# Two cross-attention layers, each followed by a mixture-of-experts block

A Trainium2 kernel in raw Bass, and a series of changes to it. Each change is traced through the code, then its result is given.

Each layer's attention runs as 23 software-pipelined steps. TensorE computes scores, from which VectorE takes row maxima in `tops`, and then transposed scores, which ScalarE exponentiates into the eight slots of `PT`. PSUM is one tensor of eight banks: transposed scores rotate through banks 3 to 5, and scores, projections, transposes and routing use banks named in small tables. Between the layers, tokens are sorted by expert through DRAM slots and pass through 22 tiles of `up`, squared ReLU and `down`; after layer 1 every token gets gated expert outputs. Every engine has its own instruction stream, and only counting semaphores such as `s_top`, `b_done`, `v_sb` and `oh_rdy` order one engine's write against another's read.

## The inputs

The reference program's inputs, by name, type and shape:

~~~text
x: float32 [8, 128, 128]
ctx_768: float32 [8, 128, 96]
L0_xattn_Wq: float32 [128, 128]
L0_xattn_bq: float32 [128]
L0_xattn_Wkv: float32 [256, 96]
L0_xattn_bkv: float32 [256]
L0_xattn_Wo: float32 [128, 128]
L0_xattn_bo: float32 [128]
L0_ffn_router_w: float32 [8, 128]
L0_ffn_expert_fc: float32 [8, 128, 512]
L0_ffn_expert_proj: float32 [8, 128, 512]
L1_xattn_Wq: float32 [128, 128]
L1_xattn_bq: float32 [128]
L1_xattn_Wk: float32 [96, 128]
L1_xattn_bk: float32 [128]
L1_xattn_Wv: float32 [96, 128]
L1_xattn_bv: float32 [128]
L1_xattn_Wo: float32 [128, 128]
L1_xattn_bo: float32 [128]
L1_ffn_Wg: float32 [128, 8]
L1_ffn_bg: float32 [8]
L1_ffn_W1: float32 [8, 128, 256]
L1_ffn_b1: float32 [8, 256]
L1_ffn_W2: float32 [8, 256, 128]
L1_ffn_b2: float32 [8, 128]
~~~

## The kernel

This version passes the check below. Parts that the changes do not touch are left out, as marked.

~~~python
import concourse.bass as bass
from concourse import mybir
from contextlib import ExitStack
import math
B, L, D = 8, 128, 128
M, DC = 128, 96
H, DH = 16, 8
E = 8
F0, F1 = 4 * D, 2 * D
N = B * L
P = 128
C0, C1 = F0 // P, F1 // P
HB = B // 2
HT = (N // 2 + E * (P - 1)) // P
TILES = 2 * HT
XS_PARTS = [(0, 2), (2, 6), (6, HT)]
SCALE = float(DH) ** -0.5
CLAMP = 10000.0 / SCALE
TEMP = 5.0
LAG = 4
YR = 4
VLAG = LAG + 1
STEPS = 2 * B + LAG + 3
PTR = 8
TRR = 4
FLOOR = 2.0 ** -96
FLOOR_SHIFT = -CLAMP + 96 * math.log(2.0) / SCALE
GATE_EPS = 1e-9
LN_EPS = 1e-5
A_COLS = dict(wk=512, wv=128, bk=4, bv=1, bq=4, wq=512)
R_COLS = dict(wo0=128, bo0=128, rw=8, wk=512, wv=128, wq=512, bq=4, bk=4, bv=1, wo1=128, bo1=128,
              wg=8, bg=8)
A_FIRST = 512 + 128 + 4 + 1
def columns(sizes):
    at, out = 0, {}
    for name, n in sizes.items():
        out[name] = (at, at + n)
        at += n
    return out, at
A_AT, A_N = columns(A_COLS)
R_AT, R_N = columns(R_COLS)
def build(nc, x_in, ctx_in, wa_in, wr_in, fc_in, proj_in, w1_in, w2_in, b2_in, out):
    fp32, bf16, i32 = mybir.dt.float32, mybir.dt.bfloat16, mybir.dt.int32
    ALU, ACT, AX = mybir.AluOpType, mybir.ActivationFunctionType, mybir.AxisListType.X
    AXY = mybir.AxisListType.XY
    slots_x = [nc.dram_tensor(f"slots_x{h}", (HT * P, D), fp32, kind="Internal").ap() for h in range(2)]
    slots_y = [nc.dram_tensor(f"slots_y{h}", (HT * P, D), fp32, kind="Internal").ap() for h in range(2)]
    ctx = ExitStack()
    with ctx:
        def sb(name, shape, dt=fp32):
            return ctx.enter_context(nc.sbuf_tensor(name, shape, dt))
        def sem(name):
            return ctx.enter_context(nc.semaphore(name))
# ... lines 54 to 72 left out
        def wcol(layer, name):
            if layer == 0 and name in A_AT:
                lo, hi = A_AT[name]
                return wa[:, lo:hi]
            lo, hi = R_AT[name + str(layer) if name in ("wo", "bo") else name]
            return wr[:, lo:hi]
# ... lines 79 to 88 left out
        PT = sb("PT", [P, PTR, 512])
# ... lines 90 to 92 left out
        OT = sb("OT", [P, B, L])
# ... lines 94 to 134 left out
        ps = ctx.enter_context(nc.psum_tensor("ps", [P, 8, 512], fp32))
# ... lines 136 to 162 left out
        y_out = [sem(f"y_out{i}") for i in range(YR)]
        moe_added = sem("moe_added")
        gathered = [sem(f"gathered{b}") for b in range(B)]
        CONSTS = 6
        SB = lambda l, j: 4 * B * l + j + 1
        BB = lambda l, b: l * B + b + 1
        y_bank = lambda layer, half: (2, 1 if layer == 0 else 7)[half]
        o_step = lambda b: VLAG + 2 * b + (3 if VLAG % 2 and 2 * b + 8 <= 2 * B else 2)
        Q_STEP = {4: (4,), 5: (5,), 6: (6, 7)}
        QS = lambda layer, i: 4 * layer + i
        FLIP = 2 * (1 - LAG % 2)
        K_BANK = [[0, 1, 2, 3, 4, 5, 6, 3], [0, 2, 1, 2, 3, 4, 5, 6]]
        S_BANK = lambda layer, j: j if layer == 1 and j < 6 else j % 3
        Q_BANK = [[5, 6, 7, 3], [2, 6, 7, 0]]
        V_BANK = [[5, 6], [7, 6]]
        LN_BANK = [[4, 4], [1, 2], [0, None], [0, 6]]
        LG_BANK = (1, 7)
        GT_BANK = (6, 7)
        UP_BANK = ((3, 4), (5, 0))
        DN_BANK = (1, 2)
        ROUTE = 0
        H_BANK, XT_BANK, Y_BANK = (3, 4), 5, 1
        RING = [{}, {}]
        for layer in range(2):
            for n in range(STEPS):
                m = n - LAG
                if layer == 1 and n == 8:
# ... lines 190 to 200 left out
                if layer == 1 and n == 10:
                    RING[1]["guard"] = len(RING[1])
        ring_at = lambda layer, what: 3 + RING[layer][what] % 3
        ring_no = lambda layer, what: len(RING[0]) * layer + RING[layer][what] + 1
        XT_NO = lambda k, half: 2 * k + half + 1 - (k == 3)
        block = ctx.enter_context(nc.Block())
        @block.sync
        def _(sp):
# ... lines 209 to 219 left out
            def shift_rows(layer):
                for b in range(B):
                    sp.wait_ge(m_sb, BB(layer, b))
                    sp.dma_start(q4[DH:P:32, :, L * b:L * b + L], mT[:, b % TRR, :]).then_inc(t_row[b % TRR], 16)
                    if layer == 1 and b >= 1:
                        expert_weights(b - 1)
            def expert_weights(e):
                sp.dma_start(w1[:, e, :], w1_in[:, e, :]).then_inc(s_w12[e], 16)
                sp.dma_start(w2[:, e], w2_in[:, e]).then_inc(s_w12[e], 16)
# ... lines 229 to 246 left out
        def _(pool):
            count = [0]
            def link(ins):
                count[0] += 1
                ins.then_inc(pool_chain, 1)
                pool.wait_ge(pool_chain, count[0])
# ... lines 253 to 265 left out
            link(nc.gpsimd.affine_select(out=before[:], in_=ones_bf[:], pattern=[[1, P]], compare_op=ALU.is_gt,
                                         fill=0.0, base=0, channel_multiplier=-1))
            def rsqrt(k, half):
                pool.wait_ge(ln_var, 2 * k + half + 1)
                sl = slice(4 * half, 4 * half + 4)
                nc.gpsimd.tensor_tensor(rstd[:, sl], ve[:, sl], minus_half[:, sl], ALU.pow).then_inc(ln_rstd, 1)
            def add_bo(layer, half):
                pool.wait_ge(s_wr, 16)
                pool.wait_ge(ln_norm, 4 * layer + half + 1)
                sl = slice(4 * half, 4 * half + 4)
                nc.gpsimd.tensor_tensor(xr[:, sl, :], xr[:, sl, :],
                                        wcol(layer, "bo").unsqueeze(1).to_broadcast([P, 4, D]),
                                        ALU.add).then_inc(bo_added, 1)
# ... lines 279 to 283 left out
            def scatter(h):
                pool.wait_ge(slot_rdy, h + 1)
                pool.wait_ge(ln_norm, 3 + h)
                for b in range(HB * h, HB * h + HB):
                    pool.indirect_dma_start(slots_x[h], bass.IndirectOffsetOnAxis(slot_i[:, b:b + 1], 0),
                                            xn[:, b, :], None).then_inc(scattered[h], 16)
            def gather(h):
                for i in range(YR):
                    pool.wait_ge(y_out[i], 16 * ((HT * (h + 1) + YR - 1 - i) // YR))
                for b in range(HB * h, HB * h + HB):
                    pool.indirect_dma_start(yg[:, b, :], None, slots_y[h],
                                            bass.IndirectOffsetOnAxis(slot_i[:, b:b + 1], 0)).then_inc(gathered[b], 16)
            pool.wait_ge(s_zero, 32)
            scatter(0)
            rsqrt(1, 1)
            scatter(1)
            pool.wait_ge(scattered[1], 16 * HB)
            for i, (lo, hi) in enumerate(XS_PARTS):
                pool.dma_start(xs[:, HT + lo:HT + hi, :],
                               slots_x[1].rearrange("(t p) d -> p t d", p=P)[:, lo:hi, :]).then_inc(xs_in[1][i], 16)
            gather(0)
            for b in range(HB):
                pool.wait_ge(gathered[b], 16)
                ins = nc.gpsimd.tensor_tensor(xr[:, b, :], xr[:, b, :], yg[:, b, :], ALU.add)
            ins.then_inc(moe_added, 1)
            rsqrt(2, 0)
            gather(1)
            for j in range(4 * B):
                if j == 2:
                    rsqrt(2, 1)
                if j == 6:
                    add_bo(1, 0)
                if j == 10:
                    add_bo(1, 1)
                if j == 4 * B - 6:
                    rsqrt(3, 0)
                pool.wait_ge(b_done, ring_no(1, ("st", j)))
                nc.gpsimd.tensor_scalar(PT[:, j % PTR, :], PT[:, j % PTR, :], 1.0, FLOOR, ALU.min, ALU.max).then_inc(p_clamp, 1)
            rsqrt(3, 1)
        @block.scalar
        def _(act):
            act.dma_start(xr[:], x_in.rearrange("(b t) d -> t b d", t=L)).then_inc(s_x, 16)
            count = [0]
            def link(ins):
                count[0] += 1
                ins.then_inc(act_chain, 1)
                act.wait_ge(act_chain, count[0])
            def ln_evac(k, half):
                act.wait_ge(ln_tr, 2 * k + half + 1)
                if k == 1 and half == 0:
                    act.wait_ge(q_ps, 8)
                if k == 2:
                    act.wait_ge(lg_ps, half + 1)
                if k == 3 and half == 0:
                    act.wait_ge(q_ps, 16)
                nc.scalar.activation(xT[:, 512 * half:512 * half + 512], ps[:, LN_BANK[k][half], :],
                                     ACT.Copy).then_inc(ln_xT, 1)
            def ln_evac_ring():
                act.wait_ge(ln_tr, 6)
                act.wait_ge(lg_ps, 2)
                nc.scalar.activation(xT[:, 512:1024], ps[:, ring_at(1, "ln"), :], ACT.Copy).then_inc(b_done, 1)
            def keys_evac(layer, i):
                act.wait_ge(k_ps, 8 * layer + i + 1)
                half, k = divmod(i, 4)
                nc.scalar.activation(k4[:, k, 512 * half:512 * half + 512], ps[:, K_BANK[layer][i], :], ACT.Identity,
                                     bias=bk4[:, layer, k:k + 1],
                                     accum_out=qk_sums[:, i:i + 1] if layer else None).then_inc(k_sb, 1)
            def values_evac(half):
                act.wait_ge(v_ps, 2 + half + 1)
                src = ps[:, V_BANK[1][half], :].rearrange("p (q g x) -> p q g x", g=4, x=16)
                dst = vaug[:].rearrange("p b (c j g) x -> p (b c) j g x", c=2, j=2)
                for j in range(2):
                    ins = nc.scalar.activation(dst[:, 8 * half:8 * half + 8, j, :, 8 * j:8 * j + 8],
                                               src[:, :, :, 8 * j:8 * j + 8], ACT.Copy)
                ins.then_inc(v_sb, 1)
            def queries_evac(layer, i):
                act.wait_ge(q_ps, 8 * layer + i + 1)
                half, k = divmod(i, 4)
                nc.scalar.activation(q4[:, k, 512 * half:512 * half + 512], ps[:, Q_BANK[layer][i], :], ACT.Identity,
                                     bias=wcol(layer, "bq")[:, k:k + 1],
                                     accum_out=qk_sums[:, 8 + i:9 + i] if layer else None).then_inc(q_sb, 1)
            def queries_evac_ring(layer, i):
                act.wait_ge(q_ps, 8 * layer + i + 1)
                nc.scalar.activation(q4[:, i % 4, 512:1024], ps[:, ring_at(layer, ("q", i)), :], ACT.Identity,
                                     bias=wcol(layer, "bq")[:, i % 4:i % 4 + 1],
                                     accum_out=qk_sums[:, 8 + i:9 + i] if layer else None).then_inc(b_done, 1)
            def guard_evac():
                act.wait_ge(guard_tot, 1)
                nc.scalar.activation(gsb[:], ps[:, ring_at(1, "guard"), 0:B + 1], ACT.Copy).then_inc(b_done, 1)
            def attention(layer):
                def exp(j):
                    act.wait_ge(st_ps, SB(layer, j))
                    if SB(layer, j) > PTR:
                        act.wait_ge(o_ps, SB(layer, j) - PTR)
                    nc.scalar.activation(PT[:, j % PTR, :], ps[:, ring_at(layer, ("st", j)), :], ACT.Exp,
                                         scale=SCALE).then_inc(b_done, 1)
                def top_evac(b):
                    act.wait_ge(m_ps, BB(layer, b))
                    if BB(layer, b) > TRR:
                        act.wait_ge(t_row[b % TRR], 16 * ((BB(layer, b) - 1) // TRR))
                    nc.scalar.activation(mT[:, b % TRR, :], ps[0:H, 7, 384:512], ACT.Copy).then_inc(m_sb, 1)
                def o_evac(b):
                    act.wait_ge(o_ps, SB(layer, 4 * b + 3))
                    if layer * B + b >= 2:
                        act.wait_ge(t_ps, layer * B + b - 1)
                    nc.scalar.activation(osb[:, b % 2, :], ps[:, 6, 0:256], ACT.Copy).then_inc(o_sb, 1)
                for n in range(STEPS):
                    m = n - LAG
                    if layer == 1 and n == 8:
                        for i in range(4, 8):
                            queries_evac_ring(1, i)
                    if 0 <= m < 2 * B:
                        exp(2 * m)
                    if n % 2 == 0 and 2 <= n <= 2 * B:
                        top_evac(n // 2 - 1)
                    if 0 <= m < 2 * B:
                        exp(2 * m + 1)
                    if layer == 0 and n < 2:
                        keys_evac(0, 4 + 2 * n)
                        keys_evac(0, 5 + 2 * n)
                    if layer == 0 and n == 2:
                        ln_evac(0, 1)
                    if layer == 0:
                        for i in Q_STEP.get(n, ()):
                            queries_evac_ring(0, i)
                    if layer == 1 and n == 7:
                        ln_evac_ring()
                    if layer == 1 and n == 10:
                        guard_evac()
                    b, last = divmod(n - VLAG, 2)
                    if last and 0 <= b < B:
                        o_evac(b)
                    if layer == 0 and n == 17:
                        ln_evac(1, 0)
                    if layer == 0 and n == 16:
                        keys_evac(1, 0)
                    if layer == 0 and 18 <= n <= 20:
                        keys_evac(1, n - 17)
                    if layer == 1 and n == 19:
                        ln_evac(3, 0)
                    if layer == 1 and n == 21:
                        gate_exp(0)
            def gate_exp(half):
                act.wait_ge(lg1_sub, half + 1)
                sl = slice(4 * half, 4 * half + 4)
                nc.scalar.activation(pr[:, sl, :], lg[:, sl, :], ACT.Exp, scale=1.0 / TEMP).then_inc(lg1_exp, 1)
            act.wait_ge(s_wa, 16)
            act.wait_ge(dve_const, 1)
            for i in range(4):
                keys_evac(0, i)
            ln_evac(0, 0)
            for i in range(4):
                queries_evac(0, i)
            attention(0)
            def fc_copy(t):
                expert = act.value_load(eid[0:1, t:t + 1], min_val=0, max_val=E - 1)
                if t >= 2:
                    act.wait_ge(h_ps, t - 1)
                nc.scalar.activation(fcb[:, t % 2, :], fc[:, bass.ds(expert, 1), :].rearrange("p a f -> p (a f)"),
                                     ACT.Copy).then_inc(fc_rdy, 1)
            keys_evac(1, 4)
            keys_evac(1, 5)
            keys_evac(1, 6)
            keys_evac(1, 7)
            act.wait_ge(eid_rdy, 1)
            act.wait_ge(s_fc, 32)
            fc_copy(0)
            ln_evac(1, 1)
            fc_copy(1)
            values_evac(0)
            values_evac(1)
            for t in range(TILES):
                act.wait_ge(h_ps, t + 1)
                if t >= 2:
                    act.wait_ge(h_sq, t - 1)
                nc.scalar.activation(hr[:, t % 2, :], ps[:, H_BANK[t % 2], :], ACT.Relu).then_inc(h_relu, 1)
                if t + 2 == HT:
                    act.wait_ge(eid_rdy, 2)
                if t + 2 < TILES:
                    fc_copy(t + 2)
                if t == 20:
                    ln_evac(2, 0)
                if t == 21:
                    queries_evac(1, 0)
# ... lines 468 to 471 left out
            def gates_evac(half):
                act.wait_ge(gT_ps, half + 1)
                nc.scalar.activation(gT[:, 4 * half:4 * half + 4, :].rearrange("p b l -> p (b l)"),
                                     ps[0:E, GT_BANK[half], :], ACT.Copy).then_inc(gT_sb, 1)
# ... lines 476 to 493 left out
        def _(dve):
            count = [0]
            def link(ins):
                count[0] += 1
                ins.then_inc(dve_chain, 1)
                dve.wait_ge(dve_chain, count[0])
# ... lines 500 to 519 left out
            def v_evac(half):
                dve.wait_ge(v_ps, half + 1)
                src = ps[:, V_BANK[0][half], :].rearrange("p (q g x) -> p q g x", g=4, x=16)
                dst = vaug[:].rearrange("p b (c j g) x -> p (b c) j g x", c=2, j=2)
                for j in range(2):
                    ins = nc.vector.tensor_copy(dst[:, 8 * half:8 * half + 8, j, :, 8 * j:8 * j + 8],
                                                src[:, :, :, 8 * j:8 * j + 8])
                ins.then_inc(v_sb, 1)
            def attention(layer):
                def tops(j):
                    dve.wait_ge(s_ps, SB(layer, j))
                    b, g = divmod(j, 4)
                    nc.vector.tensor_reduce(mx[:, b, 4 * g:4 * g + 4], ps[:, S_BANK(layer, j), :].rearrange("p (k m) -> p k m", m=M),
                                            axis=AX, op=ALU.max).then_inc(s_top, 1)
                def clip_tops(b):
                    dve.wait_ge(s_top, SB(layer, 4 * b + 3))
                    link(nc.vector.tensor_scalar(mx[:, b, :], mx[:, b, :], -CLAMP, CLAMP, ALU.max, ALU.min))
                    nc.vector.tensor_scalar(mx[:, b, :], mx[:, b, :], FLOOR_SHIFT, None, ALU.max).then_inc(top_clip, 1)
                def norm(b):
                    dve.wait_ge(t_ps, BB(layer, b))
                    t = ps[:, 7, 0:256].rearrange("p (q x) -> p q x", x=32)
                    link(nc.vector.reciprocal(rc[:, b % 2, :].rearrange("p (q j) -> p q j", j=2), t[:, :, 16:18]))
                    if layer * B + b >= 2:
                        dve.wait_ge(a_ps, layer * B + b - 1)
                    nc.vector.tensor_tensor(
# ... lines 545 to 548 left out
                def ot(b):
                    dve.wait_ge(a_ps, BB(layer, b))
                    ins = nc.vector.tensor_scalar(OT[:, b, :], ps[:, 7, 256:384], wcol(layer, "bv"), None, ALU.add)
                    ins.then_inc(ot_sb, 1)
                def guarded(half):
                    dve.wait_ge(ot_sb, BB(1, 4 * half + 3))
                    sl = slice(4 * half, 4 * half + 4)
                    nc.vector.copy_predicated(OT[:, sl, :], nan_any[:, 0:1].unsqueeze(2).to_broadcast([P, 4, L]),
                                              vmean[:, sl].unsqueeze(2).to_broadcast([P, 4, L])).then_inc(ot_guarded, 1)
# ... lines 558 to 610 left out
            def guard_count():
                dve.wait_ge(b_done, ring_no(1, ("q", 7)))
                link(nc.vector.tensor_tensor(tn2[:], qk_sums[:], qk_sums[:], ALU.not_equal))
                nc.vector.tensor_reduce(nan_rows[:], tn2[:], axis=AX, op=ALU.add).then_inc(guard_cnt, 1)
            def guard_means():
                dve.wait_ge(b_done, ring_no(1, "guard"))
                nc.vector.tensor_scalar(vmean[:], gsb[:, 0:B], 1.0 / M, wcol(1, "bv"), ALU.mult, ALU.add).then_inc(nan_known, 1)
                nc.vector.tensor_scalar(nan_any[:], gsb[:, B:B + 1], 0.5, None, ALU.is_gt).then_inc(nan_known, 1)
                dve.wait_ge(nan_known, 2)
            def moe_add():
                for b in range(HB, B):
                    dve.wait_ge(gathered[b], 16)
                    ins = nc.vector.tensor_tensor(xr[:, b, :], xr[:, b, :], yg[:, b, :], ALU.add)
                link(ins)
# ... lines 625 to 645 left out
            def gate_tops(half):
                sl = slice(4 * half, 4 * half + 4)
                link(first_max(pr, m1, oh2, sl))
                link(nc.vector.scalar_tensor_tensor(p2[:, sl, :], oh2[:, sl, :], -2.0, pr[:, sl, :], ALU.mult, ALU.add))
                link(first_max(p2, m2, gates, sl))
            def gate_values(half):
# ... lines 652 to 657 left out
                nc.vector.tensor_tensor(gates[:, sl, :], gates[:, sl, :], gsum[:, sl].unsqueeze(2).to_broadcast([P, 4, E]),
                                        ALU.mult).then_inc(gates_rdy, 1)
            def choose(h):
                bs = slice(HB * h, HB * h + HB)
                dve.wait_ge(lg_ps, h + 1)
                link(nc.vector.tensor_copy(lg[:, bs, :], ps[:, ROUTE, 0:E * HB].rearrange("p (b e) -> p b e", e=E)))
                first_max(lg, m1, oh, bs).then_inc(oh_rdy, 1)
            def place_tiles_of_experts(h):
                dve.wait_ge(cum_ps, h + 1)
                link(nc.vector.tensor_scalar(tiles_i[:, h, :], ps[:, ROUTE, 96:104], float(P - 1), None, ALU.add))
                link(nc.vector.tensor_scalar(tiles_i[:, h, :], tiles_i[:, h, :], 7, None, ALU.logical_shift_right))
                link(nc.vector.tensor_copy(tiles_f[:, h, :], tiles_i[:, h, :]))
                link(nc.vector.tensor_tensor(upsel[:, h], upto[:], tiles_f[:, h, :].unsqueeze(1).to_broadcast([P, E, E]), ALU.mult))
            def place_bases(h):
                link(nc.vector.tensor_reduce(ends[:, h, :], upsel[:, h], axis=AX, op=ALU.add))
                link(nc.vector.tensor_tensor(base[:, h, :], ends[:, h, :], tiles_f[:, h, :], ALU.subtract))
                link(nc.vector.tensor_scalar(base[:, h, :], base[:, h, :], float(P), None, ALU.mult))
            def place_slots(h):
                bs = slice(HB * h, HB * h + HB)
                link(nc.vector.tensor_tensor(oh2[:, bs, :], ps[:, ROUTE, 64:96].rearrange("p (b e) -> p b e", e=E),
                                             base[:, h, :].unsqueeze(1).to_broadcast([P, HB, E]), ALU.add))
                link(nc.vector.tensor_tensor(oh2[:, bs, :], oh2[:, bs, :], oh[:, bs, :], ALU.mult))
                link(nc.vector.tensor_reduce(slot_f[:, bs], oh2[:, bs, :], axis=AX, op=ALU.add))
                nc.vector.tensor_copy(slot_i[:, bs], slot_f[:, bs]).then_inc(slot_rdy, 1)
            def place_experts(h):
                link(nc.vector.tensor_tensor(cmp[:, h], ends[:, h, :].unsqueeze(1).to_broadcast([P, HT, E]),
                                             tile_no[:].unsqueeze(2).to_broadcast([P, HT, E]), ALU.is_le))
                ts = slice(HT * h, HT * h + HT)
                link(nc.vector.tensor_reduce(eid_f[:, ts], cmp[:, h], axis=AX, op=ALU.add))
                nc.vector.tensor_scalar(eid[:, ts], eid_f[:, ts], float(E - 1), None, ALU.min).then_inc(eid_rdy, 1)
            def place(h):
                place_tiles_of_experts(h)
                place_bases(h)
                place_slots(h)
            link(nc.vector.memset(vaug[:], 0.0))
            va = vaug[:].rearrange("p b (c j g) x -> p (b c) j g x", c=2, j=2)
# ... lines 694 to 699 left out
            dve.wait_ge(s_x, 16)
            ln_stats(0, 0)
            ln_stats(0, 1)
            dve.wait_ge(s_wa, 16)
            dve.wait_ge(s_ctx, 16)
            ln_normalise(0, 0)
            ln_normalise(0, 1)
            nc.vector.tensor_reduce(ctxsum[:], ctxT[:].rearrange("p (b m) -> p b m", m=M), axis=AX,
                                    op=ALU.add).then_inc(guard_in, 1)
            dve.wait_ge(s_wr, 16)
            nc.vector.tensor_scalar(bk4[:, 1, :], wcol(1, "bk"), shift_row[:, 0:1], None, ALU.subtract).then_inc(dve_const, 1)
            attention(0)
            def xsT_evac(t):
                dve.wait_ge(xsT_ps, t + 1)
                if t >= 2:
                    dve.wait_ge(h_ps, t - 1)
                nc.vector.tensor_copy(xsT[:, t % 2, :], ps[:, XT_BANK, 0:P]).then_inc(xsT_sb, 1)
            def y_evac(t):
                dve.wait_ge(yt_ps, t + 1)
                if t >= YR:
                    dve.wait_ge(y_out[t % YR], 16 * (t // YR))
                nc.vector.tensor_copy(ys[:, t % YR, :], ps[:, Y_BANK, 0:D]).then_inc(yt_sb, 1)
            xsT_evac(0)
            choose(1)
            for t in range(TILES):
                if t + 1 < TILES:
                    xsT_evac(t + 1)
                dve.wait_ge(h_relu, t + 1)
                if t >= 2:
                    dve.wait_ge(yt_ps, t - 1)
                nc.vector.tensor_tensor(h2[:, t % 2, :], hr[:, t % 2, :], hr[:, t % 2, :], ALU.mult).then_inc(h_sq, 1)
                if t >= 1:
                    y_evac(t - 1)
                if t == 1:
                    place_tiles_of_experts(1)
                if t == 2:
                    place_bases(1)
                if t == 3:
                    place_slots(1)
                if t == 4:
                    place_experts(1)
                if t == 17:
                    dve.wait_ge(moe_added, 1)
                    ln_stats(2, 0)
                if t == 18:
                    ln_normalise(2, 0)
            y_evac(TILES - 1)
            attention(1)
            for idx in range(2 * E):
                half, e = divmod(idx, E)
                dve.wait_ge(gates_rdy, half + 1)
                dve.wait_ge(dn_ps, idx + 1)
# ... lines 752 to 773 left out
        def _(pe):
            mm = nc.tensor.matmul
            def k_proj(layer, i):
                half, k = divmod(i, 4)
                mm(ps[:, K_BANK[layer][i], :], wcol(layer, "wk")[0:DC, P * k:P * k + P],
                   ctxT[:, 512 * half:512 * half + 512], start=True, stop=True).then_inc(k_ps, 1)
            def v_proj(layer, half):
                for i in range(4):
                    b = 4 * half + i
                    ins = mm(ps[:, V_BANK[layer][half], 128 * i:128 * i + 128], ctxT[:, M * b:M * b + M],
                             wcol(layer, "wv")[0:DC, :], start=True, stop=True)
                ins.then_inc(v_ps, 1)
            def ln_transpose(k, half):
                pe.wait_ge(ln_norm, 2 * k + half + 1)
                for i in range(4):
                    ins = nc.tensor.transpose(ps[:, LN_BANK[k][half], 128 * i:128 * i + 128], xn[:, 4 * half + i, :], ident[:])
                ins.then_inc(ln_tr, 1)
            def q_proj(layer, i):
                half, k = divmod(i, 4)
                if k == 0:
                    pe.wait_ge(ln_xT, 4 * layer + half + 1)
                mm(ps[:, Q_BANK[layer][i], :], wcol(layer, "wq")[:, P * k:P * k + P], xT[:, 512 * half:512 * half + 512],
                   start=True, stop=True).then_inc(q_ps, 1)
            def second_half(layer, n):
                if layer == 0 and n == 0:
                    pe.wait_ge(ln_xT, 1)
                    k_proj(0, 4)
                    pe.wait_ge(q_sb, 1)
                    k_proj(0, 5)
                if layer == 0 and n == 1:
                    pe.wait_ge(q_sb, 2)
                    k_proj(0, 6)
                    pe.wait_ge(q_sb, 4)
                    k_proj(0, 7)
                if layer == 0 and n == 2:
                    pe.wait_ge(k_sb, 5)
                    ln_transpose(0, 1)
                    pe.wait_ge(k_sb, 6)
                    v_proj(0, 0)
                if layer == 0 and n == 3:
                    pe.wait_ge(k_sb, 7)
                    v_proj(0, 1)
                if layer == 0:
                    for i in Q_STEP.get(n, ()):
                        query(0, i)
                if layer == 1 and n == 7:
                    pe.wait_ge(b_done, ring_no(1, "ln") - 3)
                    pe.wait_ge(ln_norm, 6)
                    for i in range(4):
                        ins = nc.tensor.transpose(ps[:, ring_at(1, "ln"), 128 * i:128 * i + 128], xn[:, 4 + i, :], ident[:])
                    ins.then_inc(ln_tr, 1)
            def query(layer, i):
                pe.wait_ge(b_done, ring_no(layer, ("q", i)) - 3)
                mm(ps[:, ring_at(layer, ("q", i)), :], wcol(layer, "wq")[:, P * (i - 4):P * (i - 4) + P], xT[:, 512:1024],
                   start=True, stop=True).then_inc(q_ps, 1)
            def second_queries():
                pe.wait_ge(b_done, ring_no(1, "ln"))
                for i in range(4, 8):
                    query(1, i)
            def attention(layer):
                def scores(n):
                    b, u = divmod(n, 2)
                    if u == 0 and b % 4 == 0:
                        pe.wait_ge(k_sb, 8 * layer + b + 4)
                        if b == 4:
                            pe.wait_ge(b_done, ring_no(layer, ("q", 7)))
                        else:
                            pe.wait_ge(q_sb, QS(layer, 4))
                    if layer == 1 and n == 3:
                        pe.wait_ge(s_top, SB(layer, 1))
                    elif n >= (4 if layer else 1):
                        pe.wait_ge(s_top, SB(layer, 2 * n - 2))
                def scores_t(m):
                    b, u = divmod(m, 2)
                    if m == 0 and layer == 0:
                        pe.wait_ge(k_sb, 8)
                        pe.wait_ge(ln_xT, 2)
                        pe.wait_ge(v_sb, 1)
                    if u == 0:
                        pe.wait_ge(t_row[b % TRR], 16 * ((BB(layer, b) - 1) // TRR + 1))
                    if ring_no(layer, ("st", 2 * m + 1)) > 3:
                        pe.wait_ge(b_done, ring_no(layer, ("st", 2 * m + 1)) - 3)
                def score(n, i, k):
                    b, u = divmod(n, 2)
                    r = 32 * (2 * u + i)
                    ins = mm(ps[:, S_BANK(layer, 2 * n + i), P * k:P * k + P], q4[r:r + 32, k, L * b:L * b + L],
                             k4[r:r + 32, k, M * b:M * b + M], start=True, stop=True, tile_position=(r, 0))
                    if k == 3:
                        ins.then_inc(s_ps, 1)
                def score_t(m, i, k):
                    b, u = divmod(m, 2)
                    r = 32 * ((2 * u + i) ^ FLIP)
                    ins = mm(ps[:, ring_at(layer, ("st", 2 * m + i)), P * k:P * k + P], k4[r:r + 32, k, M * b:M * b + M],
                             q4[r:r + 32, k, L * b:L * b + L], start=True, stop=True, tile_position=(r, 0))
                    if k == 3:
                        ins.then_inc(st_ps, 1)
                def top_transpose(b):
                    if layer == 0:
                        pe.wait_ge(s_top, SB(layer, 4 * b + 3))
                    else:
                        pe.wait_ge(top_clip, b + 1)
                    at = b - 4
                    if b == 0:
                        pe.wait_ge(q_sb, QS(layer, 3))
                    if at >= 0:
                        pe.wait_ge(ot_sb, BB(layer, at))
                    elif b > 0:
                        pe.wait_ge(m_sb, BB(layer, b - 1))
                    nc.tensor.transpose(ps[0:H, 7, 384:512], mx[:, b, :], ident[:]).then_inc(m_ps, 1)
                def values(j):
                    b, at = divmod(j, 4)
# ... lines 885 to 890 left out
                    if at == 0:
                        if b % 4 == 0:
                            pe.wait_ge(v_sb, 2 * layer + 2)
                        if b > 0:
                            pe.wait_ge(o_sb, BB(layer, b - 1))
# ... lines 896 to 908 left out
                def a_transpose(b):
                    pe.wait_ge(att_sb, BB(layer, b))
                    nc.tensor.transpose(ps[:, 7, 256:384], att[:, b % 2, :], ident[:]).then_inc(a_ps, 1)
                def out_proj(half):
                    pe.wait_ge(s_wr, 16)
                    pe.wait_ge(s_top, SB(layer, 4 * B - 3 + half))
                    if layer == 0 and half == 1:
                        pe.wait_ge(k_sb, 11)
                    if layer == 0:
                        pe.wait_ge(ot_sb, BB(0, 4 * half + 3))
# ... lines 919 to 924 left out
                for n in range(STEPS):
# ... lines 926 to 939 left out
                    if layer == 1 and n == 10:
# ... lines 941 to 943 left out
                        mm(ps[:, ring_at(1, "guard"), 0:B], wcol(1, "wv")[0:DC, :], ctxsum[:], start=True, stop=True)
                        mm(ps[:, ring_at(1, "guard"), B:B + 1], ones[:], nan_rows[:], start=True, stop=True).then_inc(guard_tot, 1)
                    for b in range(B):
                        if n == o_step(b) + 1:
# ... lines 948 to 959 left out
                    if layer == 0 and n == 16:
                        pe.wait_ge(s_top, SB(0, 4 * B - 1))
                        k_proj(1, 0)
                    if layer == 0 and n == 17:
# ... lines 964 to 968 left out
                    if layer == 0 and n == 19:
                        pe.wait_ge(k_sb, 10)
                        k_proj(1, 3)
                        ranks(0)
                    if layer == 1 and n == 18:
                        pe.wait_ge(s_top, SB(1, 4 * B - 2))
                        ln_transpose(3, 0)
                    if layer == 1 and n == 20:
                        pe.wait_ge(s_top, SB(1, 4 * B - 1))
                        gate_scores(0)
                    if layer == 1 and n == 21:
# ... lines 980 to 1012 left out
            def gates_transpose(half):
                pe.wait_ge(gates_rdy, half + 1)
                for i in range(4):
                    ins = nc.tensor.transpose(ps[0:E, GT_BANK[half], L * i:L * i + L], gates[:, 4 * half + i, :], ident[:])
                ins.then_inc(gT_ps, 1)
            def gated_b2(half):
# ... lines 1019 to 1022 left out
                ins.then_inc(b2_ps, 1)
            def router(h):
                pe.wait_ge(ln_xT, 3 + h)
                if h == 0:
                    pe.wait_ge(k_sb, 9)
                if h == 1:
                    pe.wait_ge(eid_rdy, 1)
                for i in range(HB):
                    b = HB * h + i
                    ins = mm(ps[:, ROUTE, E * i:E * i + E], xT[:, L * b:L * b + L], wcol(0, "rw"), start=True, stop=True)
                ins.then_inc(lg_ps, 1)
            def ranks(h):
                pe.wait_ge(oh_rdy, h + 1)
                mine = oh[:, HB * h:HB * h + HB, :]
                mm(ps[:, ROUTE, 64:96], before[:], mine.rearrange("p b e -> p (b e)"), start=True, stop=False)
                for b in range(HB - 1):
                    mm(ps[:, ROUTE, 64 + E * (b + 1):96].rearrange("p (b e) -> p b e", e=E), ones_bf[:],
                       mine[:, b:b + 1, :].to_broadcast([P, HB - 1 - b, E]), start=False, stop=(b == HB - 2))
                for b in range(HB):
                    ins = mm(ps[:, ROUTE, 96:104], ones_bf[:], mine[:, b, :], start=(b == 0), stop=(b == HB - 1))
                ins.then_inc(cum_ps, 1)
            pe.wait_ge(s_ctx, 16)
            pe.wait_ge(s_wa, 16)
            for i in range(4):
                k_proj(0, i)
            pe.wait_ge(pool_const, CONSTS)
            ln_transpose(0, 0)
            pe.wait_ge(s_wq, 16)
            for i in range(3):
                q_proj(0, i)
            pe.wait_ge(k_sb, 4)
            q_proj(0, 3)
            attention(0)
            for i in range(4, 8):
                k_proj(1, i)
            pe.wait_ge(k_sb, 12)
            ln_transpose(1, 1)
            v_proj(1, 0)
            pe.wait_ge(k_sb, 16)
            def xs_transpose(t):
                for i, (lo, _) in enumerate(XS_PARTS):
                    if t % HT == lo:
                        pe.wait_ge(xs_in[t // HT][i], 16)
                if t >= 1:
                    pe.wait_ge(xsT_sb, t)
                nc.tensor.transpose(ps[:, XT_BANK, 0:P], xs[:, t, :], ident[:]).then_inc(xsT_ps, 1)
            def up(t):
                pe.wait_ge(xsT_sb, t + 1)
                pe.wait_ge(fc_rdy, t + 1)
                if t >= 2:
                    pe.wait_ge(h_relu, t - 1)
                for c in range(C0):
                    ins = mm(ps[:, H_BANK[t % 2], P * c:P * c + P], fcb[:, t % 2, P * c:P * c + P], xsT[:, t % 2, :],
                             start=True, stop=True)
                ins.then_inc(h_ps, 1)
            def down(t):
                expert = pe.value_load(eid[0:1, t:t + 1], min_val=0, max_val=E - 1)
                pe.wait_ge(h_sq, t + 1)
                if t >= 1:
                    pe.wait_ge(yt_sb, t)
                for c in range(C0):
                    ins = mm(ps[:, Y_BANK, 0:D], h2[:, t % 2, P * c:P * c + P],
                             proj[:, bass.ds(expert, 1), c, :].rearrange("p a d -> p (a d)"),
                             start=(c == 0), stop=(c == C0 - 1))
                ins.then_inc(yt_ps, 1)
            xs_transpose(0)
            v_proj(1, 1)
            router(1)
            pe.wait_ge(eid_rdy, 1)
            for t in range(TILES):
                if t + 1 < TILES:
                    xs_transpose(t + 1)
                up(t)
                if t == 1:
                    ranks(1)
                if t == HT:
                    pe.wait_ge(eid_rdy, 2)
                if t >= 1:
                    down(t - 1)
                if t == 20:
                    ln_transpose(2, 0)
                if t == 21:
                    q_proj(1, 0)
                    q_proj(1, 1)
            q_proj(1, 2)
            down(TILES - 1)
            q_proj(1, 3)
# ... lines 1110 to 1127 left out
_OUT = (8, 128, 128)
def kernel(**inputs):
# ... lines 1130 to 1132 left out
    def get(name):
        return np.asarray(inputs[name])
    def rows(a):
        out = np.zeros((P, a.shape[1]), a.dtype)
        out[:a.shape[0]] = a
        return out
    def spaced(a):
        out = np.zeros((a.shape[0], 4, 4, 32), a.dtype)
        out[..., 0:DH] = a.reshape(a.shape[0], 4, 4, DH)
        return out.reshape(a.shape[0], 512)
    def bias4(a):
        out = np.zeros((4, 32, 4), a.dtype)
        out[:, 0:DH, :] = a.reshape(4, 4, DH).transpose(1, 2, 0)
        return out.reshape(P, 4)
    def spread(a):
        return np.broadcast_to(a[None, :], (P, a.shape[0]))
# ... lines 1149 to 1173 left out
    for name, a in arrays.items():
        in_map["in_" + name] = np.ascontiguousarray(a)
        args.append(nc.dram_tensor("in_" + name, in_map["in_" + name].shape, mybir.dt.from_np(in_map["in_" + name].dtype), kind="ExternalInput").ap())
    out = nc.dram_tensor("out", (N, D), mybir.dt.float32, kind="ExternalOutput").ap()
# ... lines 1178 to 1181 left out
~~~

## The check

Each version is built for the chip and then run in the instruction-level simulator with its race detector on. The run must end, and the outputs must be finite and agree with the reference within bounds. A version can fail by a data race (a PSUM bank conflict among them), a semaphore race, a deadlock, NaN or inf, wrong values, a read of memory that it has not written, or a refusal by the build. The simulator fills memory that was never written with NaN and refuses most reads of bytes that still belong to an earlier tile.

## Change 1, to the kernel above

~~~diff
--- before.py
+++ after.py
@@ -839,9 +839,7 @@
                             pe.wait_ge(b_done, ring_no(layer, ("q", 7)))
                         else:
                             pe.wait_ge(q_sb, QS(layer, 4))
-                    if layer == 1 and n == 3:
-                        pe.wait_ge(s_top, SB(layer, 1))
-                    elif n >= (4 if layer else 1):
+                    if n >= 1:
                         pe.wait_ge(s_top, SB(layer, 2 * n - 2))
                 def scores_t(m):
                     b, u = divmod(m, 2)
@@ -849,6 +847,8 @@
                         pe.wait_ge(k_sb, 8)
                         pe.wait_ge(ln_xT, 2)
                         pe.wait_ge(v_sb, 1)
+                    if m == 0 and layer == 1:
+                        pe.wait_ge(v_sb, 4)
                     if u == 0:
                         pe.wait_ge(t_row[b % TRR], 16 * ((BB(layer, b) - 1) // TRR + 1))
                     if ring_no(layer, ("st", 2 * m + 1)) > 3:
~~~

The change makes `scores` wait on `s_top` at `SB(layer, 2 * n - 2)` from step 1 in both layers, and makes layer 1's first `scores_t` wait for `v_sb` at 4. Two things are to be checked: whether `tops` can raise `s_top` to each awaited count without a score issued later, and whether both `values_evac` calls raise `v_sb` to 4 without waiting on `scores_t`.

`tops(j)` waits for `s_ps` at `SB(layer, j)`, and `score` raises that count at `k == 3` of score j, which belongs to step j // 2. Step n now asks for `SB(layer, 2 * n - 2)`, which names the first score of step n - 1. In layer 1, where `SB(1, j)` is 33 + j, steps 1, 2 and 3 ask for 33, 35 and 37, so for scores 0, 2 and 4, each issued one step earlier. Layer 0 already waited from step 1, and layer 1 keeps its counts from step 4 on. The 37 exceeds the former 34, so banks 0 and 1 are read before scores 6 and 7 enter them.

`values_evac(0)` and `values_evac(1)` raise `v_sb` to 3 and 4. Both stand on ACT ahead of its tile loop and wait for `v_ps` 3 and 4 from `v_proj(1, 0)` and `v_proj(1, 1)`, which PE issues before its own loop. `down(21)` waits for `h_sq` 22, DVE raises that after `h_relu` 22, and ACT raises `h_relu` behind both evacuations. The count is therefore 4 before `scores_t(0)` of layer 1 asks.

Verdict: it passes the check.

Result: the version passed the check.

## Change 2, on top of change 1

~~~diff
--- before.py
+++ after.py
@@ -308,14 +308,13 @@
             ins.then_inc(moe_added, 1)
             rsqrt(2, 0)
             gather(1)
+            rsqrt(2, 1)
             for j in range(4 * B):
-                if j == 2:
-                    rsqrt(2, 1)
                 if j == 6:
                     add_bo(1, 0)
                 if j == 10:
                     add_bo(1, 1)
-                if j == 4 * B - 6:
+                if j == 4 * B - 8:
                     rsqrt(3, 0)
                 pool.wait_ge(b_done, ring_no(1, ("st", j)))
                 nc.gpsimd.tensor_scalar(PT[:, j % PTR, :], PT[:, j % PTR, :], 1.0, FLOOR, ALU.min, ALU.max).then_inc(p_clamp, 1)
@@ -709,6 +708,7 @@
             dve.wait_ge(s_wr, 16)
             nc.vector.tensor_scalar(bk4[:, 1, :], wcol(1, "bk"), shift_row[:, 0:1], None, ALU.subtract).then_inc(dve_const, 1)
             attention(0)
+            choose(1)
             def xsT_evac(t):
                 dve.wait_ge(xsT_ps, t + 1)
                 if t >= 2:
@@ -720,7 +720,6 @@
                     dve.wait_ge(y_out[t % YR], 16 * (t // YR))
                 nc.vector.tensor_copy(ys[:, t % YR, :], ps[:, Y_BANK, 0:D]).then_inc(yt_sb, 1)
             xsT_evac(0)
-            choose(1)
             for t in range(TILES):
                 if t + 1 < TILES:
                     xsT_evac(t + 1)
@@ -730,13 +729,13 @@
                 nc.vector.tensor_tensor(h2[:, t % 2, :], hr[:, t % 2, :], hr[:, t % 2, :], ALU.mult).then_inc(h_sq, 1)
                 if t >= 1:
                     y_evac(t - 1)
+                if t == 0:
+                    place_tiles_of_experts(1)
                 if t == 1:
-                    place_tiles_of_experts(1)
+                    place_bases(1)
                 if t == 2:
-                    place_bases(1)
+                    place_slots(1)
                 if t == 3:
-                    place_slots(1)
-                if t == 4:
                     place_experts(1)
                 if t == 17:
                     dve.wait_ge(moe_added, 1)
@@ -839,7 +838,11 @@
                             pe.wait_ge(b_done, ring_no(layer, ("q", 7)))
                         else:
                             pe.wait_ge(q_sb, QS(layer, 4))
-                    if n >= 1:
+                    if layer == 1 and n in (1, 2):
+                        pass
+                    elif layer == 1 and n in (3, 4, 5):
+                        pe.wait_ge(s_top, SB(layer, 2 * n - 5))
+                    elif n >= 1:
                         pe.wait_ge(s_top, SB(layer, 2 * n - 2))
                 def scores_t(m):
                     b, u = divmod(m, 2)
@@ -847,8 +850,6 @@
                         pe.wait_ge(k_sb, 8)
                         pe.wait_ge(ln_xT, 2)
                         pe.wait_ge(v_sb, 1)
-                    if m == 0 and layer == 1:
-                        pe.wait_ge(v_sb, 4)
                     if u == 0:
                         pe.wait_ge(t_row[b % TRR], 16 * ((BB(layer, b) - 1) // TRR + 1))
                     if ring_no(layer, ("st", 2 * m + 1)) > 3:
@@ -1059,6 +1060,8 @@
             ln_transpose(1, 1)
             v_proj(1, 0)
             pe.wait_ge(k_sb, 16)
+            v_proj(1, 1)
+            router(1)
             def xs_transpose(t):
                 for i, (lo, _) in enumerate(XS_PARTS):
                     if t % HT == lo:
@@ -1086,15 +1089,13 @@
                              start=(c == 0), stop=(c == C0 - 1))
                 ins.then_inc(yt_ps, 1)
             xs_transpose(0)
-            v_proj(1, 1)
-            router(1)
             pe.wait_ge(eid_rdy, 1)
             for t in range(TILES):
                 if t + 1 < TILES:
                     xs_transpose(t + 1)
+                if t == 0:
+                    ranks(1)
                 up(t)
-                if t == 1:
-                    ranks(1)
                 if t == HT:
                     pe.wait_ge(eid_rdy, 2)
                 if t >= 1:
~~~

The change gives layer 1 its own early `s_top` waits in `scores`, drops the `v_sb` wait, and moves `v_proj(1, 1)`, `router(1)`, `choose(1)`, `ranks(1)`, the placement and two `rsqrt` calls earlier. Two things are to be checked: whether `tops` has read each `S_BANK` bank before it is rewritten in steps 3 to 5, and whether `rsqrt(2, 1)` gets `ln_var` before any `p_clamp` increment.

`S_BANK` puts layer 1's scores 0 to 5 in banks 0 to 5 and later ones in bank j % 3. Step 3 writes scores 6 and 7 to banks 0 and 1 after `s_top` `SB(1, 1)` = 34, which counts `tops(0)` and `tops(1)`. Step 4 writes scores 8 and 9 to banks 2 and 0, and its wait is `SB(1, 3)` = 36.

Bank 2 last held score 2, and `tops(2)` is inside that count. Bank 0 holds score 6, whose reader `tops(6)` raises `s_top` to 39. So DVE may start `tops(6)` on bank 0 once score 6 is done, while PE, content with 36, writes score 9 there. The Trainium skill's page "PSUM — Partial Sum Buffer" counts two engines on one bank and quadrant as a collision. Step 5 has the same gap, 38 against bank 2, but runs later.

On Pool, `gather(1)` raises `gathered[4]` to `gathered[7]` for `moe_add` ahead of `rsqrt(2, 1)`, and nothing there orders bank 0. The read and the write race.

Verdict: it fails with a data race.

Result: the version failed with a data race.

~~~text
PsumBankConflict: PSUM bank conflict (core 0): PE WRITE(ps) and the earlier DVE READ(ps) both use PSUM bank 0, partitions 0-31, and nothing orders them: the earlier instruction is DVE instruction #249 and engine PE is only synchronized with DVE instructions through #246. Two engines may not access one 2048-byte PSUM bank within the same 32-partition quadrant at the same time, reads included and whether or not their bytes overlap (here partitions 0-127 on DVE and 0-127 on PE): the bank is one single-ported RAM per partition and the hardware does not arbitrate. On trn2 the NEFF runs to completion and NRT reports TRAINIUM_NC_ERROR_TYPE_PSUM_COLLISION (NRT_EXEC_COMPLETED_WITH_ERR, code 1004), a colliding read can return corrupted data and a colliding Activation or DVE write is mostly dropped; measured for every pairing of a PE write, an Activation read or write and a DVE read or write in one block, clean across quadrants and across banks. Order the two with a semaphore wait, or put them on different banks. (neuron-cc's scheduler fences such pairs, in a pass concourse does not run; Tile serializes the accesses to each PSUM bank.)
[cut]
~~~

## Change 3, on top of change 1

~~~diff
--- before.py
+++ after.py
@@ -172,9 +172,8 @@
         QS = lambda layer, i: 4 * layer + i
         FLIP = 2 * (1 - LAG % 2)
         K_BANK = [[0, 1, 2, 3, 4, 5, 6, 3], [0, 2, 1, 2, 3, 4, 5, 6]]
-        S_BANK = lambda layer, j: j if layer == 1 and j < 6 else j % 3
         Q_BANK = [[5, 6, 7, 3], [2, 6, 7, 0]]
-        V_BANK = [[5, 6], [7, 6]]
+        V_BANK = [[5, 6], [3, 4]]
         LN_BANK = [[4, 4], [1, 2], [0, None], [0, 6]]
         LG_BANK = (1, 7)
         GT_BANK = (6, 7)
@@ -419,6 +418,11 @@
                         keys_evac(1, 0)
                     if layer == 0 and 18 <= n <= 20:
                         keys_evac(1, n - 17)
+                    if layer == 1 and n < 2:
+                        keys_evac(1, 4 + 2 * n)
+                        keys_evac(1, 5 + 2 * n)
+                    if layer == 1 and n in (2, 3):
+                        values_evac(n - 2)
                     if layer == 1 and n == 19:
                         ln_evac(3, 0)
                     if layer == 1 and n == 21:
@@ -441,17 +445,11 @@
                     act.wait_ge(h_ps, t - 1)
                 nc.scalar.activation(fcb[:, t % 2, :], fc[:, bass.ds(expert, 1), :].rearrange("p a f -> p (a f)"),
                                      ACT.Copy).then_inc(fc_rdy, 1)
-            keys_evac(1, 4)
-            keys_evac(1, 5)
-            keys_evac(1, 6)
-            keys_evac(1, 7)
+            ln_evac(1, 1)
             act.wait_ge(eid_rdy, 1)
             act.wait_ge(s_fc, 32)
             fc_copy(0)
-            ln_evac(1, 1)
             fc_copy(1)
-            values_evac(0)
-            values_evac(1)
             for t in range(TILES):
                 act.wait_ge(h_ps, t + 1)
                 if t >= 2:
@@ -529,7 +527,7 @@
                 def tops(j):
                     dve.wait_ge(s_ps, SB(layer, j))
                     b, g = divmod(j, 4)
-                    nc.vector.tensor_reduce(mx[:, b, 4 * g:4 * g + 4], ps[:, S_BANK(layer, j), :].rearrange("p (k m) -> p k m", m=M),
+                    nc.vector.tensor_reduce(mx[:, b, 4 * g:4 * g + 4], ps[:, j % 3, :].rearrange("p (k m) -> p k m", m=M),
                                             axis=AX, op=ALU.max).then_inc(s_top, 1)
                 def clip_tops(b):
                     dve.wait_ge(s_top, SB(layer, 4 * b + 3))
@@ -709,6 +707,7 @@
             dve.wait_ge(s_wr, 16)
             nc.vector.tensor_scalar(bk4[:, 1, :], wcol(1, "bk"), shift_row[:, 0:1], None, ALU.subtract).then_inc(dve_const, 1)
             attention(0)
+            choose(1)
             def xsT_evac(t):
                 dve.wait_ge(xsT_ps, t + 1)
                 if t >= 2:
@@ -720,7 +719,6 @@
                     dve.wait_ge(y_out[t % YR], 16 * (t // YR))
                 nc.vector.tensor_copy(ys[:, t % YR, :], ps[:, Y_BANK, 0:D]).then_inc(yt_sb, 1)
             xsT_evac(0)
-            choose(1)
             for t in range(TILES):
                 if t + 1 < TILES:
                     xsT_evac(t + 1)
@@ -730,13 +728,13 @@
                 nc.vector.tensor_tensor(h2[:, t % 2, :], hr[:, t % 2, :], hr[:, t % 2, :], ALU.mult).then_inc(h_sq, 1)
                 if t >= 1:
                     y_evac(t - 1)
+                if t == 0:
+                    place_tiles_of_experts(1)
                 if t == 1:
-                    place_tiles_of_experts(1)
+                    place_bases(1)
                 if t == 2:
-                    place_bases(1)
+                    place_slots(1)
                 if t == 3:
-                    place_slots(1)
-                if t == 4:
                     place_experts(1)
                 if t == 17:
                     dve.wait_ge(moe_added, 1)
@@ -816,6 +814,19 @@
                 if layer == 0:
                     for i in Q_STEP.get(n, ()):
                         query(0, i)
+                if layer == 1 and n == 0:
+                    k_proj(1, 4)
+                    k_proj(1, 5)
+                if layer == 1 and n == 1:
+                    k_proj(1, 6)
+                    pe.wait_ge(q_sb, QS(1, 2))
+                    k_proj(1, 7)
+                if layer == 1 and n == 2:
+                    pe.wait_ge(k_sb, 13)
+                    v_proj(1, 0)
+                if layer == 1 and n == 3:
+                    pe.wait_ge(k_sb, 14)
+                    v_proj(1, 1)
                 if layer == 1 and n == 7:
                     pe.wait_ge(b_done, ring_no(1, "ln") - 3)
                     pe.wait_ge(ln_norm, 6)
@@ -856,7 +867,7 @@
                 def score(n, i, k):
                     b, u = divmod(n, 2)
                     r = 32 * (2 * u + i)
-                    ins = mm(ps[:, S_BANK(layer, 2 * n + i), P * k:P * k + P], q4[r:r + 32, k, L * b:L * b + L],
+                    ins = mm(ps[:, (2 * n + i) % 3, P * k:P * k + P], q4[r:r + 32, k, L * b:L * b + L],
                              k4[r:r + 32, k, M * b:M * b + M], start=True, stop=True, tile_position=(r, 0))
                     if k == 3:
                         ins.then_inc(s_ps, 1)
@@ -1053,12 +1064,9 @@
             pe.wait_ge(k_sb, 4)
             q_proj(0, 3)
             attention(0)
-            for i in range(4, 8):
-                k_proj(1, i)
             pe.wait_ge(k_sb, 12)
             ln_transpose(1, 1)
-            v_proj(1, 0)
-            pe.wait_ge(k_sb, 16)
+            router(1)
             def xs_transpose(t):
                 for i, (lo, _) in enumerate(XS_PARTS):
                     if t % HT == lo:
@@ -1086,15 +1094,13 @@
                              start=(c == 0), stop=(c == C0 - 1))
                 ins.then_inc(yt_ps, 1)
             xs_transpose(0)
-            v_proj(1, 1)
-            router(1)
             pe.wait_ge(eid_rdy, 1)
             for t in range(TILES):
                 if t + 1 < TILES:
                     xs_transpose(t + 1)
+                if t == 0:
+                    ranks(1)
                 up(t)
-                if t == 1:
-                    ranks(1)
                 if t == HT:
                     pe.wait_ge(eid_rdy, 2)
                 if t >= 1:
~~~

The change moves layer 1's last key and value projections into `attention(1)`, uses score banks `j % 3`, puts values in banks 3 and 4, and advances the second half's routing. Two things are to be checked: whether banks 3 and 4 are evacuated before each next writer among `k_proj`, `v_proj` and `score_t`, and whether `router(1)`, `choose(1)` and `ranks(1)` form no circular wait.

Bank 3 is written by `up(20)`, `k_proj(1, 4)`, `v_proj(1, 0)` and then `score_t`; bank 4 by `up(21)`, `k_proj(1, 5)`, `v_proj(1, 1)` and `score_t`. `down(21)` waits for `h_sq` 22, which follows `h_relu` 22, so both are free before step 0. `v_proj(1, 0)` waits for `k_sb` 13, raised by `keys_evac(1, 4)`, and `v_proj(1, 1)` for 14, raised by `keys_evac(1, 5)`. `scores_t(0)`, in step 4, waits for `v_sb` 4, so both `values_evac` reads precede `score_t`. Scores stay in banks 0 to 2, and the wait on score 2n - 2 covers the earlier readers of step n's two banks.

`ln_transpose(1, 1)` raises `ln_tr` to 4, ACT's next instruction after `attention(0)`, `ln_evac(1, 1)`, raises `ln_xT` to 4, and `router(1)`, whose other wait, `eid_rdy` 1, belongs to the first half, then raises `lg_ps` to 2. `choose(1)`, first on DVE after `attention(0)`, needs only that 2 and raises `oh_rdy` to 2. `xsT_evac(0)` follows and frees `xs_transpose(1)`. `ranks(1)` finds its count and raises `cum_ps` ahead of `up(0)`, so each wait points to earlier work.

Verdict: it passes the check.

Result: the version passed the check.

## Change 4, to the kernel above

This one passes the check and is taken as given; a later change starts from it.

~~~diff
--- before.py
+++ after.py
@@ -308,14 +308,13 @@
             ins.then_inc(moe_added, 1)
             rsqrt(2, 0)
             gather(1)
+            rsqrt(2, 1)
             for j in range(4 * B):
-                if j == 2:
-                    rsqrt(2, 1)
                 if j == 6:
                     add_bo(1, 0)
                 if j == 10:
                     add_bo(1, 1)
-                if j == 4 * B - 6:
+                if j == 4 * B - 8:
                     rsqrt(3, 0)
                 pool.wait_ge(b_done, ring_no(1, ("st", j)))
                 nc.gpsimd.tensor_scalar(PT[:, j % PTR, :], PT[:, j % PTR, :], 1.0, FLOOR, ALU.min, ALU.max).then_inc(p_clamp, 1)
@@ -709,6 +708,7 @@
             dve.wait_ge(s_wr, 16)
             nc.vector.tensor_scalar(bk4[:, 1, :], wcol(1, "bk"), shift_row[:, 0:1], None, ALU.subtract).then_inc(dve_const, 1)
             attention(0)
+            choose(1)
             def xsT_evac(t):
                 dve.wait_ge(xsT_ps, t + 1)
                 if t >= 2:
@@ -720,7 +720,6 @@
                     dve.wait_ge(y_out[t % YR], 16 * (t // YR))
                 nc.vector.tensor_copy(ys[:, t % YR, :], ps[:, Y_BANK, 0:D]).then_inc(yt_sb, 1)
             xsT_evac(0)
-            choose(1)
             for t in range(TILES):
                 if t + 1 < TILES:
                     xsT_evac(t + 1)
@@ -730,13 +729,13 @@
                 nc.vector.tensor_tensor(h2[:, t % 2, :], hr[:, t % 2, :], hr[:, t % 2, :], ALU.mult).then_inc(h_sq, 1)
                 if t >= 1:
                     y_evac(t - 1)
+                if t == 0:
+                    place_tiles_of_experts(1)
                 if t == 1:
-                    place_tiles_of_experts(1)
+                    place_bases(1)
                 if t == 2:
-                    place_bases(1)
+                    place_slots(1)
                 if t == 3:
-                    place_slots(1)
-                if t == 4:
                     place_experts(1)
                 if t == 17:
                     dve.wait_ge(moe_added, 1)
@@ -1059,6 +1058,8 @@
             ln_transpose(1, 1)
             v_proj(1, 0)
             pe.wait_ge(k_sb, 16)
+            v_proj(1, 1)
+            router(1)
             def xs_transpose(t):
                 for i, (lo, _) in enumerate(XS_PARTS):
                     if t % HT == lo:
@@ -1086,15 +1087,13 @@
                              start=(c == 0), stop=(c == C0 - 1))
                 ins.then_inc(yt_ps, 1)
             xs_transpose(0)
-            v_proj(1, 1)
-            router(1)
             pe.wait_ge(eid_rdy, 1)
             for t in range(TILES):
                 if t + 1 < TILES:
                     xs_transpose(t + 1)
+                if t == 0:
+                    ranks(1)
                 up(t)
-                if t == 1:
-                    ranks(1)
                 if t == HT:
                     pe.wait_ge(eid_rdy, 2)
                 if t >= 1:
~~~

## Change 5, on top of change 3

~~~diff
--- before.py
+++ after.py
@@ -172,8 +172,9 @@
         QS = lambda layer, i: 4 * layer + i
         FLIP = 2 * (1 - LAG % 2)
         K_BANK = [[0, 1, 2, 3, 4, 5, 6, 3], [0, 2, 1, 2, 3, 4, 5, 6]]
+        S_BANK = lambda layer, j: j if layer == 1 and j < 6 else j % 3
         Q_BANK = [[5, 6, 7, 3], [2, 6, 7, 0]]
-        V_BANK = [[5, 6], [3, 4]]
+        V_BANK = [[5, 6], [7, 6]]
         LN_BANK = [[4, 4], [1, 2], [0, None], [0, 6]]
         LG_BANK = (1, 7)
         GT_BANK = (6, 7)
@@ -307,14 +308,13 @@
             ins.then_inc(moe_added, 1)
             rsqrt(2, 0)
             gather(1)
+            rsqrt(2, 1)
             for j in range(4 * B):
-                if j == 2:
-                    rsqrt(2, 1)
                 if j == 6:
                     add_bo(1, 0)
                 if j == 10:
                     add_bo(1, 1)
-                if j == 4 * B - 6:
+                if j == 4 * B - 8:
                     rsqrt(3, 0)
                 pool.wait_ge(b_done, ring_no(1, ("st", j)))
                 nc.gpsimd.tensor_scalar(PT[:, j % PTR, :], PT[:, j % PTR, :], 1.0, FLOOR, ALU.min, ALU.max).then_inc(p_clamp, 1)
@@ -1094,13 +1094,15 @@
                              start=(c == 0), stop=(c == C0 - 1))
                 ins.then_inc(yt_ps, 1)
             xs_transpose(0)
+            v_proj(1, 1)
+            router(1)
             pe.wait_ge(eid_rdy, 1)
             for t in range(TILES):
                 if t + 1 < TILES:
                     xs_transpose(t + 1)
-                if t == 0:
+                up(t)
+                if t == 1:
                     ranks(1)
-                up(t)
                 if t == HT:
                     pe.wait_ge(eid_rdy, 2)
                 if t >= 1:
~~~

The change restores the `S_BANK` definition and value banks 7 and 6, moves two `rsqrt` calls earlier, adds `v_proj(1, 1)` and `router(1)` before the tile loop, and puts `ranks(1)` after `up(1)`. Two things are to be checked: whether each `values_evac` count on `v_ps` stands for the projection it reads, and whether every `router(1)` write to bank `ROUTE` is ordered against `choose(1)`.

Layer 0 accounts for `v_ps` 2, and `values_evac(half)` waits for 3 and 4. The added `v_proj(1, 1)` before the tile loop is the third increment, so `values_evac(0)` can read bank 7 before `v_proj(1, 0)` of step 2 has written it. That is a fault, but it lies in `attention(1)`, behind all 22 tiles.

The version it starts from already calls `router(1)` after `ln_transpose(1, 1)`, and the diff adds a second call after `xs_transpose(0)`. `router(0)` raises `lg_ps` to 1, the first `router(1)` to 2, the second to 3. `choose(1)` stands directly behind DVE's `attention(0)` and waits for 2, so the first call releases its `tensor_copy` of `ps[:, ROUTE, 0:E * HB]`, bank 0.

The second call waits for `ln_xT` 4 and `eid_rdy` 1, both met by then, and `xs_transpose(0)` ahead of it waits only for `xs_in`. PE's first wait on `xsT_sb` comes later still. Four matmuls therefore write columns 0 to 31 of bank 0 with nothing ordering them against DVE's read of those columns. This race is met first.

Verdict: it fails with a data race.

Result: the version failed with a data race.

~~~text
PsumBankConflict: PSUM bank conflict (core 0): DVE READ(ps) and the earlier PE WRITE(ps) both use PSUM bank 0, partitions 0-31, and nothing orders them: the earlier instruction is PE instruction #493 and engine DVE is only synchronized with PE instructions through #484. Two engines may not access one 2048-byte PSUM bank within the same 32-partition quadrant at the same time, reads included and whether or not their bytes overlap (here partitions 0-127 on PE and 0-127 on DVE): the bank is one single-ported RAM per partition and the hardware does not arbitrate. On trn2 the NEFF runs to completion and NRT reports TRAINIUM_NC_ERROR_TYPE_PSUM_COLLISION (NRT_EXEC_COMPLETED_WITH_ERR, code 1004), a colliding read can return corrupted data and a colliding Activation or DVE write is mostly dropped; measured for every pairing of a PE write, an Activation read or write and a DVE read or write in one block, clean across quadrants and across banks. Order the two with a semaphore wait, or put them on different banks. (neuron-cc's scheduler fences such pairs, in a pass concourse does not run; Tile serializes the accesses to each PSUM bank.)
[cut]
~~~

## Change 6, on top of change 4

~~~diff
--- before.py
+++ after.py
@@ -708,7 +708,6 @@
             dve.wait_ge(s_wr, 16)
             nc.vector.tensor_scalar(bk4[:, 1, :], wcol(1, "bk"), shift_row[:, 0:1], None, ALU.subtract).then_inc(dve_const, 1)
             attention(0)
-            choose(1)
             def xsT_evac(t):
                 dve.wait_ge(xsT_ps, t + 1)
                 if t >= 2:
@@ -720,6 +719,7 @@
                     dve.wait_ge(y_out[t % YR], 16 * (t // YR))
                 nc.vector.tensor_copy(ys[:, t % YR, :], ps[:, Y_BANK, 0:D]).then_inc(yt_sb, 1)
             xsT_evac(0)
+            choose(1)
             for t in range(TILES):
                 if t + 1 < TILES:
                     xsT_evac(t + 1)
@@ -729,13 +729,13 @@
                 nc.vector.tensor_tensor(h2[:, t % 2, :], hr[:, t % 2, :], hr[:, t % 2, :], ALU.mult).then_inc(h_sq, 1)
                 if t >= 1:
                     y_evac(t - 1)
-                if t == 0:
+                if t == 1:
                     place_tiles_of_experts(1)
-                if t == 1:
+                if t == 2:
                     place_bases(1)
-                if t == 2:
+                if t == 3:
                     place_slots(1)
-                if t == 3:
+                if t == 4:
                     place_experts(1)
                 if t == 17:
                     dve.wait_ge(moe_added, 1)
~~~

The change moves `choose(1)` back behind `xsT_evac(0)` and runs each second-half placement step one tile later, leaving PE's order as it was. Two things are to be checked: whether `ranks(1)`, waiting on `oh_rdy` before `up(0)`, has already issued all that `xsT_evac(0)` and `choose(1)` need, and whether bank `ROUTE` keeps the rank results until `place_slots(1)` reads them.

PE issues `router(1)`, `xs_transpose(0)`, `xs_transpose(1)`, `ranks(1)` and `up(0)` in that order. `router(1)` waits for `ln_xT` 4, which `ln_evac(1, 1)` raises behind `fc_copy(0)`, and `fc_copy(0)` has no `h_ps` wait because t is below 2. `xsT_evac(0)` needs `xsT_ps` 1, from `xs_transpose(0)`, and its `xsT_sb` 1 lets `xs_transpose(1)` go. `choose(1)` next needs `lg_ps` 2, raised by `router(1)` ahead of both transposes, and raises `oh_rdy` to 2. So `ranks(1)` waits only on work already issued.

`ranks(1)` writes columns 64 to 103 of bank 0. The loop's `xs_transpose`, `up` and `down` write banks 5, 3 or 4, and 1. The next writer of bank 0 is `ln_transpose(2, 0)` at t == 20, which waits for `ln_norm` 5 from `ln_normalise(2, 0)`, at t == 18 on DVE. `place_slots(1)` reads bank 0 at t == 3 and its `link` waits for that read. The slots and, at t == 4, `eid_rdy` 2 still come ahead of `xs_transpose(11)`, issued at t == 10. The results stay until they are read.

Verdict: it passes the check.

Result: the version passed the check.
